# A change to a kernel

A Trainium2 kernel in Tile for eight cores. Each change is traced through the code before it is run; then its result is given, and at the end why.

## The inputs

From the reference program:

~~~python
kernel_name = 'mk_vit_tower_d1_tok_img1024_r4_0c5a11'
~~~

The reference program's inputs, by name, type and shape, before any split over the cores:

~~~text
x: bfloat16 [16, 3, 96, 96]
L0_tok_weight: bfloat16 [256, 768]
L0_tok_class_token: bfloat16 [1, 1, 256]
L0_tok_pos_embedding: bfloat16 [1, 1, 256]
L0_attn_Wqkv: bfloat16 [256, 768]
L0_attn_Wout: bfloat16 [256, 256]
L0_attn_bout: bfloat16 [256]
L0_ffn_w_q: bfloat16 [256, 512]
L0_ffn_w_k: bfloat16 [256, 512]
L0_ffn_w_gate: bfloat16 [256, 64]
L0_ffn_value_experts: bfloat16 [8, 8, 256, 64]
L0_ffn_output_experts: bfloat16 [8, 8, 64, 256]
~~~

## The kernel

This version passes the check below. Parts that the changes do not touch are left out, as marked.

~~~python
import numpy as np
import ml_dtypes
from concourse import bass, mybir
BF = mybir.dt.bfloat16
F32 = mybir.dt.float32
ALU = mybir.AluOpType
ACT = mybir.ActivationFunctionType
AX = mybir.AxisListType
NEG = -1.0e30
MAGIC = 12582912.0
P = 37
T = 74
def input_shard_spec():
    return {"x": (("core_a", "core_b", "hbm"), None, None, None)}
def _consts():
# ... lines 16 to 20 left out
            full[: a.shape[0]] = a
            cols[name] = (off, a.shape[0], a.shape[1])
            off += a.shape[1]
            parts.append(full)
        return np.concatenate(parts, 1).astype(bf), cols
    perm = np.zeros((72, 72))
    for b in range(2):
        for c in range(3):
            for h in range(6):
                for s in range(2):
                    perm[b * 36 + c * 12 + h * 2 + s, (c * 2 + s) * 12 + b * 6 + h] = 1
    a_items = [("perm", perm), ("eye6", np.eye(6)), ("ident", np.eye(128))]
    i2 = np.zeros((P, 128))
    i2[:, :P] = np.eye(P)
    i2[:, 64 : 64 + P] = np.eye(P)
    k = np.arange(P)
    onesb = np.zeros((128, 128))
    onesb[:P, :P] = 1
    onesb[64 : 64 + P, 64 : 64 + P] = 1
    i2x = np.zeros((128, P))
    i2x[:P] = np.eye(P)
    i2x[64 : 64 + P] = np.eye(P)
    swp = np.zeros((128, 128))
    for r in range(128):
        swp[r ^ 1, r] = 1
    sel = np.zeros((2, 128, 128))
    for u in range(2):
        for q in range(128):
            sel[u, 2 * (q % 64) + u, q] = 1
    l2 = np.zeros((2, T))
    l2[0] = 1
    l2[1, 0] = 1
    l2[1, P] = 1
    b_items = [
        ("i2", i2),
        ("mkq", np.where(k[:, None] > k[None, :], NEG, 0.0)),
        ("mqk", np.where(k[None, :] > k[:, None], NEG, 0.0)),
        ("onesb", onesb),
        ("i2x", i2x),
        ("swp", swp),
        ("sel0", sel[0]),
        ("sel1", sel[1]),
        ("l2", l2),
        ("rev", np.tile(8.0 - np.arange(8), (128, 1))),
    ]
    ca, acols = pack(a_items)
    i = np.arange(8, dtype=np.float32)
    theta = np.power(np.float32(10000.0), np.float32(-2.0) * (i - np.float32(1.0)) / np.float32(16)).astype(np.float32)
    ang = np.arange(P, dtype=np.float32)[:, None] * theta[None, :]
    cos, sin = np.cos(ang), np.sin(ang)
    r = np.arange(128)
    pair = (r % 16) // 2
    sgn = np.where(r % 2 == 0, -1.0, 1.0)
    ct = np.tile(cos[:, pair].T, (1, 2))
    st = np.tile((sin[:, pair] * sgn[None, :]).T, (1, 2))
    cs = np.where((r % 32 < 16)[:, None], ct, st)
    cb, bcols = pack(b_items + [("ct", ct), ("st", st), ("cs", cs)])
    return ca, acols, cb, bcols
def kernel(tc, ins, outs):
    nc = tc.nc
    ca_np, acols, cb_np, bcols = _consts()
    ca_d = nc.inline_tensor(ca_np, name="ca_const")
    cb_d = nc.inline_tensor(cb_np, name="cb_const")
    x = ins["x"]
    with (
        tc.sbuf_pool(name="sb", bufs=1) as sb,
        tc.psum_pool(name="ps", bufs=1) as pp,
    ):
      with tc.manual_schedule():
        def ps(name, shape, bank, dt=F32):
            return pp.tile(shape, dt, name=name, offset=bank * 2048)
        def st(name, shape, dt=BF):
            return sb.tile(shape, dt, name=name)
        mm = nc.tensor.matmul
        V_ = nc.vector
        S_ = nc.scalar
        G_ = nc.gpsimd
        X = st("X", [72, 768])
        CA = st("CA", list(ca_np.shape))
        W = st("W", [128, 2, 768])
# ... lines 101 to 108 stand in the diff
        V = st("V", [128, 4, 8, 4, 64])
        V2 = st("V2", [128, 4, 4, 4, 128])
        O = st("O", [128, 32, 256])
        S_.preload_act_table_set("natural_log_exp_and_others")
        dma = nc.sync.dma_start
        tw = ins["L0_tok_weight"].rearrange("(c p) n -> p c n", c=2)
        wor = ins["L0_attn_Wout"].rearrange("(c j r) n -> j r c n", j=4, r=16)
        vr = ins["L0_ffn_value_experts"].rearrange("e h (p c) k -> e p h (c k)", c=4)
        orr = ins["L0_ffn_output_experts"].rearrange("e (g h) k d -> g (h k) e d", h=2)
        Ov = O[:].rearrange("p (g e) d -> p g e d", g=4)
        pc = lambda n: ins[n].rearrange("(p c) n -> p c n", c=2)
# ... lines 120 to 126 stand in the diff
        S_.dma_start(out=W[:, 1], in_=tw[:, 1])
        wz = st("wz", [128, 512])
        V_.memset(wz[:, 0:256].bitcast(F32), 0.0)
        V_.memset(wz[:, 256:512].bitcast(F32), 0.0)
        onef = st("onef", [128, 128], F32)
        G_.memset(onef[:], 1.0)
        ones = st("ones", [128, 128])
# ... lines 134 to 139 stand in the diff
        xTs, sqs = [], []
        for i in range(2):
            xT = st(f"xT{i}", [128, 2, 2, 64])
            G_.memset(xT[:, :, :, 36:64].bitcast(F32), 0.0)
            xTs.append(xT)
            sqs.append(st(f"sq{i}", [128, 2, 2, 64]))
        v1 = st("v1", [128, 272])
        G_.memset(v1[:, 256:272], 0.0)
        G_.memset(Wo[:].bitcast(F32), 0.0)
        dma(out=Wqkv[:], in_=pc("L0_attn_Wqkv"))
        dma(out=CB[:], in_=cb_d[:, :])
        dma(out=R2[0:1, :], in_=ins["L0_tok_pos_embedding"][0])
        dma(out=R2[1:2, :], in_=ins["L0_tok_class_token"][0])
        dma(out=Wq[:], in_=pc("L0_ffn_w_q"))
        load_wo(0)
        load_wo(1)
# ... lines 156 to 163 stand in the diff
        for g in range(4):
            dma(out=Ov[:, g], in_=orr[g])
        def ca(name, rows=None, hi=None):
            o, r, n = acols[name]
            return CA[0 : (rows or r), o : o + (hi or n)]
        def cb(name, rows=None):
            o, r, n = bcols[name]
            return CB[0 : (rows or r), o : o + n]
        ident = ca("ident")
        warm = ps("warm", [128, 512], 5)
        def fill(n, cols=512):
            for _ in range(n):
                mm(warm[:, 0:cols], lhsT=wz[:, 0:128], rhs=wz[:, 0:cols], start=True, stop=True)
        A = st("A", [72, 6])
        X2 = st("X2", [72, 6, 128])
        Xw = X[:].rearrange("r (p w q) -> r w p q", p=8, w=6)
        X2w = X2[:].rearrange("r w (p q) -> r w p q", p=8)
        V_.tensor_reduce(out=A[:], in_=Xw, axis=AX.XY, op=ALU.max, apply_absolute_value=True)
        S_.copy(out=X2w[:, 0:4], in_=Xw[:, 0:4])
        G_.tensor_copy(out=X2w[:, 4:6], in_=Xw[:, 4:6])
        idp = st("idp", [128, 64, 2])
        o = acols["ident"][0]
        for u in range(2):
            r = slice(64 * u, 64 * u + 64)
            G_.tensor_copy(out=idp[r], in_=CA[r, o + 64 * u : o + 64 * u + 64].unsqueeze(2).broadcast_to([64, 64, 2]))
        psA = ps("psA", [6, 72], 3, BF)
        psX = ps("psX", [128, 6, 72], 2, BF)
        psU = ps("psU", [128, 1], 6)
        psW = [ps("psW0", [128, 3, 256], 0, BF), ps("psW1", [128, 3, 256], 1, BF)]
        psB = ps("psB", [128, 2, 6, 12], 4)
        WA = st("WA", [128, 2, 768])
        U16 = mybir.dt.uint16
        def wabs(c):
            V_.tensor_scalar(out=WA[:, c].bitcast(U16), in0=W[:, c].bitcast(U16), scalar1=0x7FFF, scalar2=None, op0=ALU.bitwise_and)
        def wsum(c):
            for g in range(6):
                mm(psU[:], lhsT=WA[:, c, g * 128 : g * 128 + 128], rhs=ones[:, 0:1], start=(c == 0 and g == 0), stop=(c == 1 and g == 5))
        def wtrans(c, gs):
            for g in gs:
                ch, s = g // 2, g % 2
                src = W[:, c, s * 384 : (s + 1) * 384].rearrange("o (n t) -> o t n", t=3)[:, ch]
                nc.tensor.transpose(out=psW[g // 3][:, g % 3, c * 128 : (c + 1) * 128], in_=src, identity=ident)
        fill(6)
        fill(1, 128)
        nc.tensor.transpose(out=psA[:], in_=A[:], identity=ca("perm"))
        for w in range(6):
            nc.tensor.transpose(out=psX[:, w], in_=X2[:, w], identity=ca("perm"))
        wabs(0)
        wtrans(0, range(6))
        M = st("M", [6, 12])
        V_.tensor_reduce(out=M[:], in_=psA[:].rearrange("w (g n) -> w n g", g=6), axis=AX.X, op=ALU.max)
        XS = st("XS", [128, 6, 72])
        S_.copy(out=XS[:], in_=psX[:])
        XTs = st("XTs", [128, 6, 72])
        Ms = st("Ms", [6, 2, 12], F32)
        V_.tensor_scalar(out=Ms[:, 1], in0=M[:], scalar1=1e-8, scalar2=1.0 / 127.0, op0=ALU.max, op1=ALU.mult)
        wabs(1)
        V_.reciprocal(out=Ms[:, 0], in_=Ms[:, 1])
        D = st("D", [6, 2, 6, 12], F32)
        def dexp(u, eng):
            eng.tensor_tensor(
                out=D[:, u], in0=Ms[:, u].unsqueeze(1).broadcast_to([6, 6, 12]),
                in1=ca("eye6").unsqueeze(2).broadcast_to([6, 6, 12]), op=ALU.mult,
            )
        def bcast(u):
            mm(psB[:, u].rearrange("p w n -> p (w n)"), lhsT=onef[0:6, :], rhs=D[:, u].rearrange("r w n -> r (w n)"), start=True, stop=True)
        dexp(0, V_)
        dexp(1, G_)
        V_.tensor_tensor(out=XTs[:], in0=XS[:], in1=XS[:], op=ALU.mult)
        wsum(0)
        wsum(1)
        bcast(0)
        asum = st("asum", [128, 1], F32)
        V_.tensor_copy(out=asum[:], in_=psU[:])
        MS = ps("MS", [128, 512], 2)
        psM2 = MS[:, 0:72]
        psS = ps("psS", [128, 1], 3)[:]
        wtrans(1, range(3))
        mm(psS, lhsT=onef[:], rhs=asum[:], start=True, stop=True)
        wtrans(1, range(3, 6))
        for g in range(6):
            mm(psM2.rearrange("p (w n) -> p w n", w=6), lhsT=ones[:], rhs=XTs[:].rearrange("p w (g n) -> p g w n", g=6)[:, g], start=(g == 0), stop=(g == 5))
        r0 = st("r0", [128, 72], F32)
        th = st("th", [128, 3], F32)
        nw = 1.0 / (256 * 768)
        U32 = mybir.dt.uint32
        Y = st("Y", [128, 6, 72], F32)
        V_.tensor_tensor(
            out=Y[:].rearrange("p g (n w) -> p w g n", w=6),
            in0=XS[:].rearrange("p w (g n) -> p w g n", g=6),
            in1=psB[:, 0].unsqueeze(2).broadcast_to([128, 6, 6, 12]),
            op=ALU.mult,
        )
        V_.tensor_scalar(out=th[:, 0:1], in0=psS, scalar1=0.5 * nw, scalar2=0.5e-5, op0=ALU.mult, op1=ALU.max)
        V_.tensor_scalar(out=th[:, 1:2], in0=psS, scalar1=-0.5 * nw, scalar2=-0.5e-5, op0=ALU.mult, op1=ALU.min)
        V_.tensor_scalar(out=th[:, 2:3], in0=psS, scalar1=0.5 * nw, scalar2=0.5e-5, op0=ALU.mult, op1=ALU.max)
        V_.tensor_scalar(out=th[:, 0:2].bitcast(U32), in0=th[:, 0:2].bitcast(U32), scalar1=1, scalar2=None, op0=ALU.bitwise_or)
        V_.tensor_scalar(out=Y[:], in0=Y[:], scalar1=MAGIC, scalar2=MAGIC - 128.0, op0=ALU.add, op1=ALU.max)
        XTq = st("XTq", [128, 6, 72])
        V_.tensor_scalar(out=XTq[:], in0=Y[:], scalar1=MAGIC + 127.0, scalar2=MAGIC, op0=ALU.min, op1=ALU.subtract)
        WT = st("WT", [128, 3, 256])
        G1 = st("G1", [128, 6, 256])
        G2 = st("G2", [128, 6, 256])
        S_.copy(out=WT[:], in_=psW[0][:])
        S_.activation(out=G1[:, 3:5], in_=psW[1][:, 0:2], func=ACT.Sign, bias=th[:, 1:2])
        S_.activation(out=r0[:], in_=psM2, func=ACT.Ln, scale=1.0 / 768.0, bias=eps6[:, 0:1])
        S_.activation(out=G2[:, 3:5], in_=psW[1][:, 0:2], func=ACT.Sign, bias=th[:, 0:1])
        S_.activation(out=r0[:], in_=r0[:], func=ACT.Exp, scale=-0.5)
        fill(4)
        bcast(1)
        psC = ps("psC", [128, 2, T], 3)
        for c in range(2):
            mm(psC[:, c], lhsT=R2[:].rearrange("r (o c) -> r c o", c=2)[:, c], rhs=cb("l2"), start=True, stop=True)
        hb = st("hb", [128, 2, T])
        h1 = st("h1", [128, 2, T], F32)
        psP = ps("psP", [128, 2, 512], 6)
        def tproj(G, gs, first=False, last=False):
            for g in gs:
                for c in range(2):
                    mm(psP[:, c, 0:72], lhsT=G[:, g].rearrange("p (o c) -> p c o", c=2)[:, c], rhs=XTq[:, g],
                       start=(first and g == gs[0]), stop=(last and g == gs[-1]))
        fill(2)
        V_.tensor_scalar(out=G1[:, 0:3], in0=WT[:], scalar1=th[:, 0:1], scalar2=2.0, op0=ALU.is_gt, op1=ALU.mult)
        V_.tensor_scalar(out=G2[:, 0:3], in0=WT[:], scalar1=th[:, 1:2], scalar2=-2.0, op0=ALU.is_lt, op1=ALU.mult)
        V_.tensor_scalar(out=G1[:, 5], in0=psW[1][:, 2], scalar1=th[:, 0:1], scalar2=2.0, op0=ALU.is_gt, op1=ALU.mult)
        V_.tensor_scalar(out=G2[:, 5], in0=psW[1][:, 2], scalar1=th[:, 1:2], scalar2=-2.0, op0=ALU.is_lt, op1=ALU.mult)
        tproj(G1, (0, 1, 2), first=True)
        tproj(G1, (3, 4))
        tproj(G2, (0, 1, 2))
# ... lines 293 to 311 stand in the diff
            w = Wqkv[:, :, src_off : src_off + 256].rearrange("p c (h r) -> p c h r", h=16)
            if not swap:
                G_.tensor_copy(out=d, in_=w)
            else:
                d = d.rearrange("p c h (i t) -> p c t h i", t=2)
                w = w.rearrange("p c h (i t) -> p c t h i", t=2)
                for c in range(2):
                    for t in range(2):
                        G_.tensor_copy(out=d[:, c, t], in_=w[:, c, 1 - t])
        pad(WX[1], 0, 256, False)
        pad(WX[1], 1, 256, False)
        pad(WX[0], 0, 0, False)
# ... lines 324 to 346 stand in the diff
            psv = ps(f"psvr{i}", [128, T + 1], bank)
            for c in range(2):
                mm(psv[:, 0:T].rearrange("p (b t) -> p b t", b=2), lhsT=oneb[:], rhs=sq[:, c, :, 0:P], start=(c == 0), stop=(c == 1))
            for c in range(2):
                mm(psv[:, T : T + 1], lhsT=sq[:, c].rearrange("p b t -> p (b t)"), rhs=oneb[:, 0:1], start=(c == 0), stop=(c == 1))
            return psv
        def ln_rstd(psv, i):
            rs = st(f"rs{i}", [128, T + 1], F32)
# ... lines 355 to 363 stand in the diff
        fl = lambda t: t[:].rearrange("p m b t -> p m (b t)")
        psK = ps("psK", [128, 4, T], 2)
        psQ = ps("psQ", [128, 4, T], 3)
        psKs = ps("psKs", [128, 4, T], 4)
        def proj(dst, lhs, rhs):
            for m in range(4):
# ... lines 370 to 378 stand in the diff
        qr = st("qr", [128, 4, 2, P])
        kr = st("kr", [128, 4, 2, P])
        m1 = st("m1", [128, 4, 2, P])
# ... lines 382 to 388 stand in the diff
        V_.tensor_tensor(out=fl(qu), in0=psQ[:], in1=rs[:, 0:T].unsqueeze(1).broadcast_to([128, 4, T]), op=ALU.mult)
        V_.tensor_scalar(out=r25[:], in0=rs[:, T : T + 1], scalar1=0.25, scalar2=None, op0=ALU.mult)
# ... lines 391 to 401 stand in the diff
            t = ps(name, [128, 2, 512], bank)
            return t, [t[:, i, 0:148].rearrange("p (m n) -> p m n", m=4) for i in range(2)]
        def init(tv, rhs):
            for v in tv:
                mm(v, lhsT=cb("i2", rows=128), rhs=rhs, start=True, stop=False, skip_group_check=True)
        def scores(tvs, q, k, K, js):
            for c in range(4):
                for j, tv in zip(js, tvs):
                    for b in range(2):
                        mm(tv[b * 64 : b * 64 + P, c], lhsT=k[32 * j : 32 * j + K, c, b], rhs=q[32 * j : 32 * j + K, c, b],
                           start=False, stop=(c == 3 and b == 1), skip_group_check=True)
        def expo(e, i, t):
            S_.activation(out=e[:, 2 * i : 2 * i + 2].rearrange("p j m n -> p j (m n)"), in_=t[:, :, 0:148], func=ACT.Exp, scale=r25[:])
        eu = st("eu", [128, 4, 4, P])
        er = st("er", [128, 4, 4, P])
        suA, suAv = pair("suA", 6)
        suB, suBv = pair("suB", 0)
        init(suAv, zer)
        init(suBv, zer)
# ... lines 421 to 443 stand in the diff
            for c in range(4):
                for j in (2 * j2, 2 * j2 + 1):
                    for b in range(2):
                        r = slice(b * 64, b * 64 + P)
                        hd = 4 * c + j
                        mm(psY[32 * j : 32 * j + 32, b, c * P : c * P + P], lhsT=v1[r, 16 * hd : 16 * hd + 32], rhs=er[r, j, c], start=True, stop=True, skip_group_check=True)
        yT = st("yT", [128, 4, 2, P])
        V_.tensor_tensor(
            out=yT[:].rearrange("p c b t -> p b c t"), in0=psY[:, :, 0:148].rearrange("p b (c t) -> p b c t", c=4),
# ... lines 453 to 488 stand in the diff
        key = st("key", [128, 8, 8], F32)
        m8 = st("m8", [128, 8], F32)
        ge = st("ge", [128, 8], F32)
        gm = st("gm", [128, 4, 8, 2])
        q2 = st("q2", [128, 4, 2, P])
        k2 = st("k2", [128, 4, 2, P])
        rb = rs2[:, 0:T].unsqueeze(1).broadcast_to([128, 4, T])
        V_.tensor_reduce(out=ml[:], in_=psG[:], axis=AX.X, op=ALU.max, negate=True)
        V_.tensor_tensor(out=eq[:], in0=psG[:], in1=ml[:].unsqueeze(2).broadcast_to([128, 8, 8]), op=ALU.add)
        V_.scalar_tensor_tensor(out=key[:], in0=eq[:], scalar=0.0, in1=cb("rev").unsqueeze(1).broadcast_to([128, 8, 8]), op0=ALU.is_ge, op1=ALU.mult)
# ... lines 499 to 512 stand in the diff
        GO = st("GO", [128, 32, T])
        ea = st("ea", [128, 2, 4, P])
        rd2 = st("rd2", [128, 2, 148], F32)
        gT = st("gT", [128, T])
        nm = st("nm", [128, 2, 4])
        DD = st("DD", [128, 2, 4, P])
        bt = lambda ap: ap.rearrange("p i (b t) -> p i b t", b=2)
        def values(c, t, aa):
            for a in aa:
                for f in range(4):
# ... lines 523 to 530 stand in the diff
                for rho in range(2):
                    e = exp_of(c * 8 + rho * 4 + i)
                    r = slice(64 * rho, 64 * rho + 64)
                    mm(t[rho][:, i, 0:T], lhsT=Z[r, 2 * e : 2 * e + 2].rearrange("r a k -> r (a k)"), rhs=gT[r], start=True, stop=True, skip_group_check=True)
# ... lines 535 to 614 stand in the diff
                r = slice(b * 64, b * 64 + P)
# ... lines 616 to 644 stand in the diff
        res = st("res", [T, 256])
        S_.copy(out=res[:].rearrange("t (d c) -> t c d", c=2), in_=psR[:])
      every = st("every", [T, 8, 256])
      with tc.collective(replica_groups=[list(range(8))], shared_outs=[every[:]], sems=1) as cc:
          (recv,) = cc.sems
          inc = cc.remote_dma_broadcast_einops(every[:], res[:], remote_sem=recv, repeat="R p f -> S p R f")
          cc.wait_inc(recv, inc, acquire=[every[:]])
      ov = outs[0].rearrange("(r b) t d -> (b t) r d", b=2)
      nc.sync.dma_start(out=ov[:, 0:4], in_=every[:, 0:4])
      S_.dma_start(out=ov[:, 4:8], in_=every[:, 4:8])
~~~

## The check

Each version is built for the chip and then run in the instruction-level simulator with its race detector on. The run must end, and the outputs must be finite and agree with the reference within bounds. A version can fail by a data race, a semaphore race, a deadlock, NaN or inf, wrong values, a read of memory that it has not written, or a refusal by the build. The simulator fills memory that was never written with NaN and refuses most reads of bytes that still belong to an earlier tile. Tile gives a tile its slot at its first write; tiles of one tag take their slots in the order in which the code first writes them, while other ready work may be reordered; a deadlock over slots is found when the kernel is built.

## Change 1, to the kernel above

~~~diff
--- before.py
+++ after.py
@@ -101,8 +101,8 @@
         Wqkv = st("Wqkv", [128, 2, 768])
         R2 = st("R2", [2, 256])
         CB = st("CB", list(cb_np.shape))
-        Wo = st("Wo", [128, 4, 256])
-        Bo = st("Bo", [1, 256])
+        Wo = st("Wo", [128, 5, 256])
+        WoC = st("WoC", [128, 5, 256])
         Wg = st("Wg", [128, 2, 64])
         Wq = st("Wq", [128, 2, 512])
         Wk = st("Wk", [128, 2, 512])
@@ -120,7 +120,7 @@
         def load_v(e):
             dma(out=V[64 * (e % 2) : 64 * (e % 2) + 64, e // 2].rearrange("p h c k -> p h (c k)"), in_=vr[e])
         def load_wo(j):
-            dma(out=Wo[32 * j : 32 * j + 16], in_=wor[j])
+            dma(out=Wo[32 * j : 32 * j + 16, 0:4], in_=wor[j])
         dma(out=X[:], in_=x.rearrange("b c (h s p) w -> (b c h s) (p w)", s=2, p=8))
         S_.dma_start(out=CA[:], in_=ca_d[:, :])
         dma(out=W[:, 0], in_=tw[:, 0])
@@ -134,6 +134,10 @@
         G_.memset(ones[:], 1.0)
         oneb = st("oneb", [128, 128])
         G_.memset(oneb[:], 1.0 / 256)
+        noneb = st("noneb", [128, 128])
+        G_.memset(noneb[:], -1.0 / 256)
+        tpb = st("tpb", [128, 2, T])
+        G_.memset(tpb[:].rearrange("p c (b t) -> p c b t", b=2)[:, :, :, 0:1], 0.0)
         eps6 = st("eps6", [128, 2], F32)
         G_.memset(eps6[:, 0:1], 1e-6)
         G_.memset(eps6[:, 1:2], 1e-5)
@@ -156,8 +160,8 @@
         dma(out=Wk[:], in_=pc("L0_ffn_w_k"))
         load_wo(2)
         load_wo(3)
+        dma(out=Wo[0:1, 4], in_=ins["L0_attn_bout"].rearrange("(o n) -> o n", o=1))
         load_v(0)
-        dma(out=Bo[:], in_=ins["L0_attn_bout"].rearrange("(o n) -> o n", o=1))
         dma(out=Wg[:], in_=pc("L0_ffn_w_gate"))
         for e in range(1, 8):
             load_v(e)
@@ -293,19 +297,27 @@
         tproj(G1, (5,))
         tproj(G2, (3, 4))
         tproj(G2, (5,), last=True)
-        S_.copy(out=h1[:], in_=psC[:])
         S_.copy(out=hb[:], in_=psC[:])
         dq = st("dq", [128, 72], F32)
         V_.scalar_tensor_tensor(
             out=dq[:].rearrange("p (n w) -> p w n", w=6), in0=psB[:, 1], scalar=th[:, 2:3],
             in1=r0[:].rearrange("p (w n) -> p w n", w=6), op0=ALU.mult, op1=ALU.mult,
         )
+        psm0 = ps("psm0", [128, 2, 512], 0)
+        for c in range(2):
+            mm(psm0[:, c, 0:T], lhsT=R2[:].rearrange("r (o c) -> r c o", c=2)[:, c], rhs=cb("l2"), start=True, stop=False)
+            for c2 in range(2):
+                mm(psm0[:, c, 0:T], lhsT=noneb[:], rhs=hb[:, c2], start=False, stop=False)
         fill(2)
-        tp = st("tp", [128, 2, 72], F32)
-        V_.tensor_tensor(out=tp[:], in0=psP[:, :, 0:72], in1=dq[:].unsqueeze(1).broadcast_to([128, 2, 72]), op=ALU.mult)
         pv = lambda t: t[:].rearrange("p c (b t) -> p c b t", b=2)[:, :, :, 1:P]
-        tpv = tp[:].rearrange("p c (b t) -> p c b t", b=2)
-        V_.tensor_tensor(out=pv(hb), in0=tpv, in1=pv(h1), op=ALU.add)
+        dqv = dq[:].rearrange("p (b t) -> p b t", b=2).unsqueeze(1).broadcast_to([128, 2, 2, 36])
+        pPv = psP[:, :, 0:72].rearrange("p c (b t) -> p c b t", b=2)
+        for c in range(2):
+            V_.tensor_tensor(out=pv(tpb)[:, c], in0=pPv[:, c], in1=dqv[:, c], op=ALU.mult)
+        V_.tensor_copy(out=h1[:], in_=psC[:])
+        for c2 in range(2):
+            for c in range(2):
+                mm(psm0[:, c, 0:T], lhsT=noneb[:], rhs=tpb[:, c2], start=False, stop=(c2 == 1))
         WX = [st(f"WX{i}", [128, 2, 4, 4, 32]) for i in range(2)]
         def pad(dst, half, src_off, swap):
             d = dst[:].rearrange("p c m j (f r) -> p c f (m j) r", f=2)[:, :, half]
@@ -324,23 +336,23 @@
         pad(WX[0], 1, 0, True)
         Z = st("Z", [128, 64, 64])
         G_.tensor_copy(out=Z[:].bitcast(F32), in_=idp[:].bitcast(F32).broadcast_to([128, 64, 32]))
-        gv = st("gv", [128, 32, T])
-        gs = st("gs", [128, 16, 2, 64])
-        G_.memset(gs[:].rearrange("p i b t -> p (i b) t")[:, :, 36:64].bitcast(F32), 0.0)
+        gv = st("gv", [128, 32, 2, 64])
+        G_.memset(gv[:].rearrange("p i b t -> p (i b) t")[:, :, 36:64].bitcast(F32), 0.0)
         for a in range(4):
             for u in range(2):
                 G_.tensor_copy(
                     out=V2[:, a].bitcast(F32).rearrange("p c f (u k) -> p c f u k", u=2)[:, :, :, u],
                     in_=V[:, a].bitcast(F32).rearrange("p (c u) f k -> p c u f k", u=2)[:, :, u],
                 )
-        def ln_center(h, i, bank):
-            psm = ps(f"psm{i}", [128, T], bank)
-            for c in range(2):
-                mm(psm[:], lhsT=oneb[:], rhs=h[:, c], start=(c == 0), stop=(c == 1))
-            V_.tensor_tensor(
-                out=xTs[i][:, :, :, 0:P], in0=h[:].rearrange("p c (b t) -> p c b t", b=2),
-                in1=psm[:].rearrange("p (b t) -> p b t", b=2).unsqueeze(1).broadcast_to([128, 2, 2, P]), op=ALU.subtract,
-            )
+        wom = st("wom", [128, 5], F32)
+        junk = st("junk", [128, 256])
+        for m in range(5):
+            S_.activation(out=junk[:], in_=Wo[:, m], func=ACT.Copy, scale=1.0 / 256, accum_out=wom[:, m : m + 1])
+        def center_wo(ms):
+            for m in ms:
+                V_.tensor_scalar(out=WoC[:, m], in0=Wo[:, m], scalar1=wom[:, m : m + 1], scalar2=None, op0=ALU.subtract)
+        def ln_center(a, b, i):
+            V_.tensor_tensor(out=xTs[i][:, :, :, 0:P], in0=a, in1=b, op=ALU.add)
             V_.tensor_tensor(out=sqs[i][:], in0=xTs[i][:], in1=xTs[i][:], op=ALU.mult)
         def ln_var(i, bank):
             sq = sqs[i]
@@ -355,9 +367,12 @@
             S_.activation(out=rs[:], in_=psv[:], func=ACT.Ln, bias=eps6[:, 1:2])
             S_.activation(out=rs[:], in_=rs[:], func=ACT.Exp, scale=-0.5)
             return rs
+        bt4 = lambda ap: ap.rearrange("p c (b t) -> p c b t", b=2)
         fill(2)
-        ln_center(hb, 0, 0)
-        V_.tensor_tensor(out=pv(h1), in0=tpv, in1=pv(h1), op=ALU.add)
+        ln_center(bt4(psm0[:, :, 0:T]), bt4(tpb[:]), 0)
+        tp = st("tp", [128, 2, 72], F32)
+        V_.tensor_tensor(out=tp[:], in0=psP[:, :, 0:72], in1=dq[:].unsqueeze(1).broadcast_to([128, 2, 72]), op=ALU.mult)
+        V_.tensor_tensor(out=pv(h1), in0=tp[:].rearrange("p c (b t) -> p c b t", b=2), in1=pv(h1), op=ALU.add)
         xT = xTs[0]
         xTf = [xT[:, c].rearrange("p b t -> p (b t)") for c in range(2)]
         xTt = [xT[:, c, :, 0:P] for c in range(2)]
@@ -370,9 +385,9 @@
                 for c in range(2):
                     mm(dst[:, m].rearrange("p (b t) -> p b t", b=2), lhsT=lhs(m, c), rhs=rhs[c], start=(c == 0), stop=(c == 1))
         wx = lambda W_: (lambda m, c: W_[:, c, m].rearrange("p j r -> p (j r)"))
-        fill(2)
+        fill(1)
         proj(psK, wx(WX[1]), xTt)
-        psvr0 = ln_var(0, 1)
+        psvr0 = ln_var(0, 0)
         proj(psQ, wx(WX[0]), xTt)
         qu = st("qu", [128, 4, 2, P])
         ku = st("ku", [128, 4, 2, P])
@@ -382,7 +397,7 @@
         m2 = st("m2", [128, 4, 2, P])
         r25 = st("r25", [128, 1], F32)
         tab = lambda n: cb(n).unsqueeze(1).broadcast_to([128, 4, T])
-        S_.copy(out=fl(ku), in_=psK[:])
+        V_.tensor_copy(out=fl(ku), in_=psK[:])
         rs = ln_rstd(psvr0, 0)
         mm(psKs[:], lhsT=cb("swp"), rhs=fl(ku), start=True, stop=True)
         V_.tensor_tensor(out=fl(m1), in0=fl(ku), in1=tab("ct"), op=ALU.mult)
@@ -391,11 +406,6 @@
         V_.tensor_tensor(out=fl(m2), in0=psKs[:], in1=tab("st"), op=ALU.mult)
         V_.tensor_tensor(out=kr[:], in0=m1[:], in1=m2[:], op=ALU.add)
         V_.tensor_tensor(out=fl(qr), in0=fl(qu), in1=tab("cs"), op=ALU.mult)
-        fill(2)
-        psV = ps("psV", [128, 256], 2)
-        for c in range(2):
-            mm(psV[:], lhsT=xTf[c], rhs=Wqkv[:, c, 512:768], start=(c == 0), stop=(c == 1))
-        S_.activation(out=v1[:, 0:256], in_=psV[:], func=ACT.Copy, scale=rs[:, T : T + 1])
         zer = wz[:, 0:148].rearrange("p (m n) -> p m n", m=4)
         mask = cb("mkq", rows=128).unsqueeze(1).broadcast_to([128, 4, P])
         def pair(name, bank):
@@ -421,23 +431,27 @@
         scores(suAv + suBv, qu, ku, 16, range(4))
         expo(eu, 0, suA)
         expo(eu, 1, suB)
+        psV = ps("psV", [128, 256], 4)
+        for c in range(2):
+            mm(psV[:], lhsT=xTf[c], rhs=Wqkv[:, c, 512:768], start=(c == 0), stop=(c == 1))
         srA, srAv = pair("srA", 2)
         init(srAv, mask)
         scores(srAv, qr, kr, 32, (0, 1))
         expo(er, 0, srA)
+        V_.tensor_scalar(out=v1[:, 0:256], in0=psV[:], scalar1=rs[:, T : T + 1], scalar2=None, op0=ALU.mult)
         srB, srBv = pair("srB", 6)
         init(srBv, mask)
         scores(srBv, qr, kr, 32, (2, 3))
         expo(er, 1, srB)
+        center_wo(range(5))
         psD = ps("psD", [128, 2, 512], 0)
         for j in range(4):
             for b in range(2):
                 r = slice(b * 64, b * 64 + P)
                 mm(psD[32 * j : 32 * j + 32, b, 0:148], lhsT=ones[r, 0:32], rhs=eu[r, j].rearrange("p m n -> p (m n)"), start=True, stop=True, skip_group_check=True)
         rd = st("rd", [128, 2, 148], F32)
-        V_.reciprocal(out=rd[:, 0], in_=psD[:, 0, 0:148])
-        S_.activation(out=rd[:, 1], in_=psD[:, 1, 0:148], func=ACT.Ln)
-        S_.activation(out=rd[:, 1], in_=rd[:, 1], func=ACT.Exp, scale=-1.0)
+        S_.activation(out=rd[:], in_=psD[:, :, 0:148], func=ACT.Ln)
+        S_.activation(out=rd[:], in_=rd[:], func=ACT.Exp, scale=-1.0)
         psY = ps("psY", [128, 2, 512], 2)
         fill(1)
         for j2 in range(2):
@@ -453,36 +467,34 @@
             in1=rd[:].rearrange("p b (c t) -> p b c t", c=4), op=ALU.mult,
         )
         psO = ps("psO", [128, 2, 512], 6)
-        for c in range(2):
-            mm(psO[:, c, 0:T], lhsT=Bo[:].rearrange("r (o c) -> r c o", c=2)[:, c], rhs=ones[0:1, 0:T], start=True, stop=False)
+        def outproj(dst, W_):
+            for c in range(2):
+                lhs = lambda ap: ap.rearrange("p (o c) -> p c o", c=2)[:, c]
+                mm(dst[:, c, 0:T], lhsT=lhs(W_[0:1, 4]), rhs=ones[0:1, 0:T], start=True, stop=False)
+                for m in range(4):
+                    mm(dst[:, c, 0:T], lhsT=lhs(W_[:, m]), rhs=yT[:, m].rearrange("p b t -> p (b t)"), start=False, stop=(m == 3))
         fill(3)
-        for c in range(2):
-            for m in range(4):
-                mm(psO[:, c, 0:T], lhsT=Wo[:, m].rearrange("p (o c) -> p c o", c=2)[:, c], rhs=yT[:, m].rearrange("p b t -> p (b t)"), start=False, stop=(m == 3))
-        hb2 = st("hb2", [128, 2, T])
-        h2 = st("h2", [128, 2, T], F32)
-        V_.tensor_tensor(out=hb2[:], in0=psO[:, :, 0:T], in1=h1[:], op=ALU.add)
+        outproj(psO, WoC)
         fill(2)
-        ln_center(hb2, 1, 0)
+        ln_center(bt4(psO[:, :, 0:T]), xTs[0][:, :, :, 0:P], 1)
         x2 = xTs[1]
         x2f = [x2[:, c].rearrange("p b t -> p (b t)") for c in range(2)]
         x2t = [x2[:, c, :, 0:P] for c in range(2)]
-        psG = ps("psG", [128, 8, 8], 1)
+        psG = ps("psG", [128, 8, 8], 4)
         psq = ps("psq", [128, 4, T], 2)
         psk = ps("psk", [128, 4, T], 3)
-        psx = ps("psx", [128, 4, T], 5)
-        fill(2)
+        psx = ps("psx", [128, 4, T], 0)
         for c in range(2):
             mm(psG[:], lhsT=x2f[c], rhs=Wg[:, c], start=(c == 0), stop=(c == 1))
         for f in range(4):
             mm(psx[:, f].rearrange("p (b t) -> p b t", b=2), lhsT=cb(f"sel{f // 2}"), rhs=x2t[f % 2], start=True, stop=True)
-        psvr1 = ln_var(1, 4)
+        psvr1 = ln_var(1, 1)
         proj(psq, lambda m, c: Wq[:, c, m * 128 : (m + 1) * 128], x2t)
         proj(psk, lambda m, c: Wk[:, c, m * 128 : (m + 1) * 128], x2t)
         x4 = st("x4", [128, 4, T])
         rs2 = st("rs2", [128, T + 1], F32)
+        S_.copy(out=x4[:], in_=psx[:])
         S_.activation(out=rs2[:], in_=psvr1[:], func=ACT.Ln, bias=eps6[:, 1:2])
-        S_.copy(out=x4[:], in_=psx[:])
         S_.activation(out=rs2[:], in_=rs2[:], func=ACT.Exp, scale=-0.5)
         ml = st("ml", [128, 8], F32)
         eq = st("eq", [128, 8, 8], F32)
@@ -499,14 +511,12 @@
         V_.tensor_reduce(out=m8[:], in_=key[:], axis=AX.X, op=ALU.max)
         V_.tensor_tensor(out=eq[:], in0=key[:], in1=m8[:].unsqueeze(2).broadcast_to([128, 8, 8]), op=ALU.is_equal)
         S_.activation(out=ge[:], in_=ml[:], func=ACT.Exp, scale=rs2[:, T : T + 1])
-        S_.activation(out=ge[:], in_=ge[:], func=ACT.Ln, bias=onef[:, 0:1])
-        S_.activation(out=ge[:], in_=ge[:], func=ACT.Exp, scale=-1.0)
         V_.tensor_tensor(out=fl(q2), in0=psq[:], in1=rb, op=ALU.mult)
+        V_.tensor_scalar(out=ge[:], in0=ge[:], scalar1=1.0, scalar2=None, op0=ALU.add)
+        V_.reciprocal(out=ge[:], in_=ge[:])
         V_.tensor_tensor(out=gm[:].rearrange("p c e t -> p c t e"), in0=eq[:].rearrange("p (c t) e -> p c t e", t=2), in1=ge[:].rearrange("p (c t) -> p c t", t=2).unsqueeze(3).broadcast_to([128, 4, 2, 8]), op=ALU.mult)
         V_.tensor_tensor(out=fl(k2), in0=psk[:], in1=rb, op=ALU.mult)
-        V_.tensor_tensor(out=h2[:], in0=psO[:, :, 0:T], in1=h1[:], op=ALU.add)
         exp_of = lambda i: i // 8 * 8 + 2 * (i % 4) + i // 4 % 2
-        vt = st("vt", [128, 32, T])
         gB = st("gB", [128, 32, T])
         vals = st("vals", [128, 4, 128])
         oT = st("oT", [128, 4, 2, P])
@@ -523,8 +533,6 @@
                     for rho in range(2):
                         mm(t[:, 4 * rho + a, 0:T], lhsT=V2[64 * rho : 64 * rho + 64, a, c, f],
                            rhs=x4[64 * rho : 64 * rho + 64, f], start=(f == 0), stop=(f == 3), skip_group_check=True)
-        def vevac(eng, c, t):
-            eng(out=vt[:, 8 * c : 8 * c + 8], in_=t[:, :, 0:T])
         def gates(c):
             t = [ps(f"psgb{c}{rho}", [128, 4, 128], 4 + rho) for rho in range(2)]
             for i in range(4):
@@ -535,80 +543,72 @@
             for rho in range(2):
                 i0 = c * 8 + rho * 4
                 S_.copy(out=gB[:, i0 : i0 + 4], in_=t[rho][:, :, 0:T])
-        def gated(c, rho, eng):
-            i0 = c * 8 + rho * 4
-            eng.tensor_tensor(out=gv[:, i0 : i0 + 4], in0=vt[:, i0 : i0 + 4], in1=gB[:, i0 : i0 + 4], op=ALU.mult)
-        def gsum(c, eng):
-            i0 = c * 8
-            eng.tensor_tensor(out=gs[:, 4 * c : 4 * c + 4, :, 0:P], in0=bt(gv[:, i0 : i0 + 4]), in1=bt(gv[:, i0 + 4 : i0 + 8]), op=ALU.add)
-        def esum(c):
-            psE = ps(f"psE{c}", [128, 128], c % 2)
-            for i in range(4):
-                mm(psE[:], lhsT=gs[:, 4 * c + i].rearrange("p b t -> p (b t)"), rhs=ident, start=(i == 0), stop=(i == 3))
+        def gated(c, t):
+            for rho in range(2):
+                i0 = c * 8 + rho * 4
+                V_.tensor_tensor(out=gv[:, i0 : i0 + 4, :, 0:P], in0=bt(t[:, 4 * rho : 4 * rho + 4, 0:T]), in1=bt(gB[:, i0 : i0 + 4]), op=ALU.mult)
+        def esum(c, bank):
+            psE = ps(f"psE{c}", [128, 128], bank)
+            for i in range(8):
+                mm(psE[:], lhsT=gv[:, 8 * c + i].rearrange("p b t -> p (b t)"), rhs=ident, start=(i == 0), stop=(i == 7))
             S_.activation(out=vals[:, c], in_=psE[:], func=ACT.Copy, scale=rs2[:, T : T + 1])
         pso = {}
         def attend(c):
-            pso[c] = ps(f"pso{c}", [128, 2, 512], (6, 2)[c % 2])
+            pso[c] = ps(f"pso{c}", [128, 2, 512], (6, 0)[c % 2])
             for p in range(2):
                 for b in range(2):
                     r = slice(b * 64, b * 64 + P)
                     mm(pso[c][64 * p : 64 * p + 64, b, 0:P], lhsT=vals[r, c, 64 * p : 64 * p + 64], rhs=ea[r, p, c], start=True, stop=True, skip_group_check=True)
-        def combine(c, eng):
+        def combine(c):
             V_.tensor_tensor(out=oT[:, c], in0=pso[c][:, :, 0:P], in1=rd2[:, :, c * P : c * P + P], op=ALU.mult)
-            eng.tensor_tensor(out=GO[:, c * 8 : c * 8 + 8], in0=gB[:, c * 8 : c * 8 + 8], in1=oT[:, c].rearrange("p b t -> p (b t)").unsqueeze(1).broadcast_to([128, 8, T]), op=ALU.mult)
+        def spread(c, i0, i1, eng):
+            eng.tensor_tensor(out=GO[:, c * 8 + i0 : c * 8 + i1], in0=gB[:, c * 8 + i0 : c * 8 + i1], in1=oT[:, c].rearrange("p b t -> p (b t)").unsqueeze(1).broadcast_to([128, i1 - i0, T]), op=ALU.mult)
         def project(c):
             for u in range(2):
                 for i in range(8 * c, 8 * c + 8):
-                    mm(psF[:, u], lhsT=O[:, exp_of(i)].rearrange("p (d c) -> p c d", c=2)[:, u], rhs=GO[:, i], start=(i == 0), stop=(i == 31), skip_group_check=True)
+                    mm(psF[:, u], lhsT=O[:, exp_of(i)].rearrange("p (d c) -> p c d", c=2)[:, u], rhs=GO[:, i], start=False, stop=(i == 31))
         vp = lambda c, bank: ps(f"psvt{c}", [128, 8, 128], bank)
-        t0 = vp(0, 0)
+        t0 = vp(0, 6)
         values(0, t0, range(4))
-        vevac(S_.copy, 0, t0)
-        t1 = vp(1, 6)
-        values(1, t1, (0, 1))
+        t1 = vp(1, 0)
+        values(1, t1, range(4))
         psGT = ps("psGT", [128, 2, 64], 4)
         for u in range(2):
             mm(psGT[64 * u : 64 * u + 64].rearrange("p b t -> p (b t)"), lhsT=gm[:].rearrange("p c e t -> p (c e t)"), rhs=ident, start=True, stop=True, skip_group_check=True)
-        values(1, t1, (2, 3))
         S_.copy(out=gT[:].rearrange("p (b t) -> p b t", b=2), in_=psGT[:, :, 0:P])
-        vevac(V_.tensor_copy, 1, t1)
-        gates(0)
-        gated(0, 0, V_)
-        gated(0, 1, V_)
-        gsum(0, V_)
-        t2 = vp(2, 0)
-        values(2, t2, range(4))
-        vevac(S_.copy, 2, t2)
         ss = ps("ss", [128, 2, 512], 2)
         sv = lambda p, o: ss[:, p, o : o + 148].rearrange("p (m n) -> p m n", m=4)
-        for o, m, lhs, rhs in ((0, "mqk", q2, k2), (148, "mkq", k2, q2)):
+        def sinit(o, m):
             for p in range(2):
                 mm(sv(p, o), lhsT=cb("i2", rows=128), rhs=cb(m, rows=128).unsqueeze(1).broadcast_to([128, 4, P]), start=True, stop=False, skip_group_check=True)
+        def sdot(o, lhs, rhs):
             for c in range(4):
                 for p in range(2):
                     for b in range(2):
                         mm(sv(p, o)[b * 64 : b * 64 + P, c], lhsT=lhs[64 * p : 64 * p + 64, c, b], rhs=rhs[64 * p : 64 * p + 64, c, b],
                            start=False, stop=(o == 0 and c == 3 and b == 1), skip_group_check=True)
+        sinit(0, "mqk")
+        gates(0)
+        sdot(0, q2, k2)
         V_.tensor_reduce(out=nm[:], in_=ss[:, :, 0:148].rearrange("p f (m n) -> p f m n", m=4), axis=AX.X, op=ALU.max, negate=True)
         G_.tensor_tensor(
             out=DD[:].rearrange("p f c n -> p (f c) n"), in0=cb("i2x").unsqueeze(1).broadcast_to([128, 8, P]),
             in1=nm[:].rearrange("p f c -> p (f c)").unsqueeze(2).broadcast_to([128, 8, P]), op=ALU.mult,
         )
         gates(1)
-        gated(1, 0, V_)
-        gated(1, 1, V_)
-        gsum(1, V_)
-        t3 = vp(3, 6)
-        values(3, t3, range(4))
-        esum(0)
+        sinit(148, "mkq")
+        sdot(148, k2, q2)
+        gated(0, t0)
+        t2 = vp(2, 6)
+        values(2, t2, range(4))
         for p in range(2):
             mm(sv(p, 148), lhsT=cb("onesb"), rhs=DD[:, p], start=False, stop=True, skip_group_check=True)
+        gates(2)
         S_.activation(out=ea[:].rearrange("p f m n -> p f (m n)"), in_=ss[:, :, 148:296], func=ACT.Exp, scale=0.125)
-        vevac(V_.tensor_copy, 3, t3)
-        gates(2)
-        esum(1)
-        gated(2, 0, G_)
-        gated(2, 1, V_)
+        gated(1, t1)
+        t3 = vp(3, 0)
+        values(3, t3, range(4))
+        gates(3)
         psd = ps("psd", [128, 2, 512], 2)
         for p in range(2):
             for b in range(2):
@@ -616,29 +616,37 @@
                 mm(psd[64 * p : 64 * p + 64, b, 0:148], lhsT=ones[r, 0:64], rhs=ea[r, p].rearrange("p m n -> p (m n)"), start=True, stop=True, skip_group_check=True)
         S_.activation(out=rd2[:], in_=psd[:, :, 0:148], func=ACT.Ln)
         S_.activation(out=rd2[:], in_=rd2[:], func=ACT.Exp, scale=-1.0)
-        gates(3)
+        esum(0, 4)
+        esum(1, 5)
+        gated(2, t2)
         attend(0)
+        gated(3, t3)
+        esum(2, 2)
+        esum(3, 3)
         attend(1)
-        gsum(2, V_)
-        gated(3, 0, V_)
-        gated(3, 1, V_)
-        gsum(3, V_)
-        combine(0, V_)
-        esum(2)
-        esum(3)
-        combine(1, V_)
+        combine(0)
+        combine(1)
+        spread(0, 0, 8, V_)
         psFt = ps("psF", [128, 2, 512], 4)
         psF = psFt[:, :, 0:T]
-        project(0)
+        for c in range(2):
+            lhs = lambda ap: ap.rearrange("p (o c) -> p c o", c=2)[:, c]
+            mm(psF[:, c], lhsT=lhs(Wo[0:1, 4]), rhs=ones[0:1, 0:T], start=True, stop=False)
+            for m in range(4):
+                mm(psF[:, c], lhsT=lhs(Wo[:, m]), rhs=yT[:, m].rearrange("p b t -> p (b t)"), start=False, stop=False)
         attend(2)
         attend(3)
-        combine(2, V_)
+        project(0)
+        combine(2)
+        spread(1, 0, 8, V_)
         project(1)
-        combine(3, V_)
+        combine(3)
+        spread(2, 0, 8, V_)
         project(2)
+        spread(3, 0, 8, V_)
         project(3)
         resT = st("resT", [128, 2, T])
-        V_.tensor_tensor(out=resT[:], in0=psF, in1=h2[:], op=ALU.add)
+        V_.tensor_tensor(out=resT[:], in0=psF, in1=h1[:], op=ALU.add)
         psR = ps("psR", [T, 2, 128], 6, BF)
         for u in range(2):
             nc.tensor.transpose(out=psR[:, u], in_=resT[:, u], identity=ident)
~~~

### Trace

1. The hunks, in order.
 - Wo grows to [128,5,256], WoC is new, Bo goes.
 - load_wo writes `Wo[..., 0:4]`.
 - noneb and tpb are new; tpb's token-0 columns are memset on GpSimd.
 - The bias DMA moves into `Wo[0:1, 4]`.
 - psm0 (banks 0-1) takes the centred residual; h1 is copied on VectorE.
 - gv becomes [128,32,2,64]; gs goes; wom, junk and center_wo are new; ln_center becomes an add.
 - tp and the h1 update move later; psvr0 goes to bank 0; ku moves to VectorE.
 - psV moves to bank 4, v1 to VectorE, rd to ScalarE.
 - outproj uses WoC; hb2 and h2 go; psG, psx and psvr1 take banks 4, 0, 1.
 - ge ends on VectorE; vt goes.
 - The expert phase is reordered, with t0/t2 in banks 6-7, t1/t3 in 0-1, psE in 4, 5, 2, 3; psF starts from Wo and yT.

2. Wo. `G_.memset(Wo[:].bitcast(F32), 0.0)` covers all five chunks before any load. load_wo gives [16,4,256] on both sides; the bias gives [1,256] on both. Chunk 4 therefore holds the bias in row 0 and zeros below, so ScalarE's `Wo[:, m]` at m=4 reads written bytes.

3. wom. Each `S_.activation(... func=ACT.Copy, scale=1.0 / 256, accum_out=wom[:, m : m + 1])` sums 256 outputs of one row into fp32. The Trainium skill states that the accumulator output adds fp32 results along the free dim. Column m=0..4 is written before center_wo reads it as a pointer scalar. Pad rows have mean 0, so WoC stays 0 there. ScalarE stalls until the bias DMA lands; that DMA, on the sync queue, waits for GpSimd's memset and for earlier loads, so no cycle forms.

4. Is psm0 the centred value? Per c: the R2·l2 product (start=True) restores psC; noneb times hb[:,0] and hb[:,1] subtracts the channel mean of the position part; noneb times tpb[:,0], tpb[:,1] subtracts that of the projection, with stop at c2=1. ln_center adds tpb: position + projection − both means. hb is no longer altered in place, so PE reads the intended position-only values. Each c has its own bank, so the second start clears no bits of the first group.

5. Are tpb's bytes all written? T=74 is 2×37. Token 0 comes from the memset; tokens 1..36 from `pv(tpb)[:, c]`, shape [128,2,36], matching `pPv[:, c]` and `dqv[:, c]`. Both b are covered for c=0 and c=1. Complete, and only one PSUM input.

6. psC is now read by ScalarE (hb) and VectorE (h1) in bank 3. The skill warns that read against read also collides. Both readers name the same tile, and Tile's bank tracker serializes two engines on one bank within a tensor. psQ takes bank 3 with a first write after the h1 copy. Ordered.

7. psm0 over banks 0-1 follows psW0 and psW1, whose last readers (WT copy, Sign, G1/G2 chunk 5) are issued earlier. psP in 6-7 is still read by the late tp; suA at bank 6 is written only after that. h1 gets `tp + h1` for tokens 1..36, token 0 from the copy.

8. Attention banks: psvr0 in 0 after ln_center read psm0; suB in 0-1 after ln_rstd read psvr0; psV in 4 after m2 read psKs; srA in 2-3 after psK and psQ readers; psD in 0-1 after `expo(eu, 1, suB)`; psY in 2-3 after srA's expo; psO in 6-7 after srB's. v1 has columns 0:256 from VectorE and 256:272 from memset, before psY. rd's Ln covers [128,2,148], all 128 partitions written by four 32-row blocks.

9. Second norm: psO is yT·WoC plus centred bias, so its channel mean is zero up to rounding. Adding `xTs[0][:, :, :, 0:P]`, already centred, gives the centred sum. Rounding through bf16 existed before with hb2; the size of the difference is comparable, though an argmax near a tie remains sensitive.

10. Router banks: psG 4 after v1 read psV; psx 0 and psvr1 1 after psD; t0 in 6-7 after ln_center read psO; t1 in 0-1 after x4 and rs2. psGT takes bank 4 after ml and eq. ge = 1/(1+exp(−max·rstd)), the same value as before.

11. gv. The memset fills columns 36:64 of all 64 (i,b) rows, then gated writes 0:37, so column 36 is rewritten in order. For c=0, rho=1, gv[4:8] takes t[:,4:8,0:74] as [128,4,2,37]. esum's lhsT is 128 columns, all written; eight matmuls replace four on pre-added pairs. Same sum.

12. Does sinit(148) with start=True damage scores at 0:148? It clears bits of banks 2-3, not data. sdot(0) has finished, and nm still reads intact values; no later matmul adds into 0:148. The 148 group then runs init, sdot, and onesb with start=False, with no other start in those banks between. Correct.

13. Slot turnover: t2 into 6-7 after gated(0); t3 into 0-1 after gated(1); psE0/psE1 into 4/5 after gates(3)'s copies; psE2/psE3 into 2/3 after rd2 read psd; pso0 into 6-7 after gated(2); pso1 into 0-1 after gated(3); pso2 and pso3 after combine(0) and combine(1); psR in 6 after combine(2). Every wait points to an earlier line, so no cycle.

14. psF in banks 4-5 follows the vals reads of psE0 and psE1. Per c one start=True bias matmul, four Wo matmuls, then projects with start=False and stop at i=31. Bank u has one start only. The result is attention + bias + experts; adding h1 replaces h2 exactly. The K=1 matmul (row strip 0) shares rows with the K=128 one behind it, and the skill says matmuls start and complete in program order.

15. Row tiles: values and gates put rho=0 and rho=1 in different banks; attend puts b=0 and b=1 in different banks. No GpSimd instruction takes a PSUM operand. Space shrinks: gs, vt, h2 and hb2 outweigh WoC and the wider gv.

16. The riskiest new access is psm0 across banks 0-1, ordered by the earlier psW readers and by ln_center before psvr0. Remaining doubt is accuracy and the builder's view of accum_out. The forecast is a pass.

Verdict before the run: it passes the check (chance of passing: 86 in 100).

### Result

The version passed the check.

## Why change 1 passed

A near version deadlocked:

~~~text
concourse.bass_interp.DeadlockException: Deadlock detected!
Tile psQ_361 (needed by I-377, InstMatmult from kernel.py::382) is waiting for a slot of tag 'offset=6144 bytes=2048 bufs=1 align_bytes=32' of pool 'ps' (bufs=1); all of that tag's slots are held by psC_274.
If the tiles on a line above must be live at the same time, raise bufs= for their tag or give some of them another tag.
If tiles on the same bytes must be live at the same time, give one of them other bytes, for example with offset= or a larger ring window.
Core 0, ins I-378, InstMatmult from kernel.py::382 deadlocked waiting for instruction I-377, InstMatmult from kernel.py::382 to start in instruction I-378
[cut]
~~~

From that version to this one (the hunks that bear on the fault; 3 others are left out):

~~~diff
--- before.py
+++ after.py
@@ -315,4 +315,5 @@
         for c in range(2):
             V_.tensor_tensor(out=pv(tpb)[:, c], in0=pPv[:, c], in1=dqv[:, c], op=ALU.mult)
+        V_.tensor_copy(out=h1[:], in_=psC[:])
         for c2 in range(2):
             for c in range(2):
@@ -421,8 +425,4 @@
         eu = st("eu", [128, 4, 4, P])
         er = st("er", [128, 4, 4, P])
-        tp = st("tp", [128, 2, 72], F32)
-        V_.tensor_tensor(out=tp[:], in0=psP[:, :, 0:72], in1=dq[:].unsqueeze(1).broadcast_to([128, 2, 72]), op=ALU.mult)
-        V_.tensor_copy(out=h1[:], in_=psC[:])
-        V_.tensor_tensor(out=pv(h1), in0=tp[:].rearrange("p c (b t) -> p c b t", b=2), in1=pv(h1), op=ALU.add)
         suA, suAv = pair("suA", 6)
         suB, suBv = pair("suB", 0)
~~~

The tightest place is bank 3, which `psC` gives up to `psQ`. `psC` has two readers, `S_.copy(out=hb[:], in_=psC[:])` and `V_.tensor_copy(out=h1[:], in_=psC[:])`, and its slot stays held until both are done. This version puts the VectorE copy right after the two `pv(tpb)` products, ahead of `ln_center` and of `proj(psQ, ...)`, so everything it needs lies earlier.

The near version put that copy after `er`, behind `V_.tensor_tensor(out=fl(qu), in0=psQ[:], ...)`. The Trainium skill gives VectorE a strict FIFO queue. Hence a ring: the `psQ` matmul waits for `psC`'s slot, the copy that frees it waits behind `qu`, and `qu` waits for `psQ`.

The message names the tile `psQ_361`, the holder `psC_274` and offset=6144, which is 3 × 2048, bank 3. It does not name the copy or `qu`; these are read from the code. That `tc.manual_schedule()` kept the engine's code order is likely. The deciding rule, one slot held until its last reader, comes from the message and the code.

The `tp` lines moved too, but they read `psP` in banks 6-7 and stood ahead of `suA` in both versions, so the message does not rest on them.

On a chip. No chip run of this version is shown, and a pass in the simulator leaves that open.

The trace in hindsight. The forecast was right. Step 6 decided it: "psQ takes bank 3 with a first write after the h1 copy". That is the order the near version broke. Step 6 stopped at "Ordered" and did not follow VectorE's queue to `qu`, the link that would close the ring. Recounted: `psm0` takes 4096 bytes, `gv` has 64 (i,b) rows, and the removed gs, vt, h2 and hb2 (9720 bytes per partition) exceed WoC and the wider gv (6016). No step that the forecast rests on is false. Step 1 is loose: `psm0` holds the position part less both means, and `ln_center` adds the projection, as step 4 says. Step 14's "exactly" holds in algebra, not bit for bit, since the fp32 sums are now taken in another order. The pass shows that the build takes `accum_out`, and it settles the doubt over accuracy for the simulator only; step 9's "comparable" rounding was a guess.

To carry over. When a reader of a PSUM tile is moved later in a manually scheduled kernel, check that on its own engine's queue it still stands before every instruction that needs the next tile of that bank.
